# A change to a kernel

A Trainium2 kernel in raw Bass. Each change is traced through the code before it is run; then its result is given, and at the end why.

## The inputs

From the reference program:

~~~python
kernel_name = 'mk_prb_d1_jaxref_r8_7be27f'
_drawn_inputs = setup_inputs
def setup_inputs(seed: int=0):
    np.random.seed(seed)
    _w = jnp.asarray
    def _L0_attn_setup():
        import jax, jax.numpy as jnp
        import numpy as np
        N, L, D_IN, H, HD, D_OUT = (4, 256, 128, 16, 64, 128)
        DIM = H * HD
        key = jax.random.key(seed)
        ks = jax.random.split(key, 5)
        s_in = 1.0 / np.sqrt(D_IN)
        s_d = 1.0 / np.sqrt(DIM)
        return {'data': jax.random.normal(ks[0], (N, L, D_IN), jnp.float32), 'W_qkv': jax.random.uniform(ks[1], (D_IN, 3 * DIM), jnp.float32, -s_in, s_in), 'b_qkv': jax.random.uniform(ks[2], (3 * DIM,), jnp.float32, -s_in, s_in), 'W_out': jax.random.uniform(ks[3], (DIM, D_OUT), jnp.float32, -s_d, s_d), 'b_out': jax.random.uniform(ks[4], (D_OUT,), jnp.float32, -s_d, s_d)}
    _L0_attn_in = _L0_attn_setup()
    def _L0_ffn_setup():
        import jax, jax.numpy as jnp
        import numpy as np
        from jax import lax
        T, B, I, M, O = (32, 64, 128, 128, 128)
        def _xavier(key, shape):
            fan_out, fan_in = shape
            limit = float(np.sqrt(6.0 / (fan_in + fan_out)))
            return jax.random.uniform(key, shape, jnp.float32, -limit, limit)
        key = jax.random.key(seed)
        ks = jax.random.split(key, 9)
        x = jax.random.normal(ks[0], (T, B, I), jnp.float32)
        return {'x': x, 'wf': _xavier(ks[1], (M, I)), 'uf': _xavier(ks[2], (M, M)), 'bf': jnp.zeros((M,), jnp.float32), 'wi': _xavier(ks[3], (M, I)), 'ui': _xavier(ks[4], (M, M)), 'bi': jnp.zeros((M,), jnp.float32), 'wc': _xavier(ks[5], (M, I)), 'uc': _xavier(ks[6], (M, M)), 'bc': jnp.zeros((M,), jnp.float32), 'wo': _xavier(ks[7], (O, I)), 'uo': _xavier(ks[8], (O, M)), 'bo': jnp.zeros((O,), jnp.float32), 'in_c': jnp.zeros((M,), jnp.float32)}
    _L0_ffn_in = _L0_ffn_setup()
    _d = {'L0_attn_data': _L0_attn_in['data'], 'L0_attn_W_qkv': _L0_attn_in['W_qkv'], 'L0_attn_b_qkv': _L0_attn_in['b_qkv'], 'L0_attn_W_out': _L0_attn_in['W_out'], 'L0_attn_b_out': _L0_attn_in['b_out'], 'L0_ffn_wf': _L0_ffn_in['wf'], 'L0_ffn_uf': _L0_ffn_in['uf'], 'L0_ffn_bf': _L0_ffn_in['bf'], 'L0_ffn_wi': _L0_ffn_in['wi'], 'L0_ffn_ui': _L0_ffn_in['ui'], 'L0_ffn_bi': _L0_ffn_in['bi'], 'L0_ffn_wc': _L0_ffn_in['wc'], 'L0_ffn_uc': _L0_ffn_in['uc'], 'L0_ffn_bc': _L0_ffn_in['bc'], 'L0_ffn_wo': _L0_ffn_in['wo'], 'L0_ffn_uo': _L0_ffn_in['uo'], 'L0_ffn_bo': _L0_ffn_in['bo'], 'L0_ffn_in_c': _L0_ffn_in['in_c']}
    _x0 = _d['L0_attn_data']
    _d['L0_attn_data'] = jax.random.normal(jax.random.fold_in(jax.random.key(seed), 1), (8, 512, 128), dtype=_x0.dtype)
    del _x0
    return _d
def setup_inputs(seed=0):
    import zlib
    import numpy as np
    out = dict(_drawn_inputs(seed))
    spreads = {'L0_ffn_bf': (0.0, 0.736),
     'L0_ffn_bi': (0.0, 0.698),
     'L0_ffn_bc': (0.0, 0.1),
     'L0_ffn_bo': (0.0, 0.1),
     'L0_ffn_in_c': (0.0, 0.8)}
    factors = {'L0_attn_W_qkv': 3.775, 'L0_attn_b_out': 3.666}
    for name, (base, spread) in spreads.items():
        noise = np.random.default_rng([zlib.crc32(name.encode()), seed]).standard_normal(out[name].shape)
        drawn = base * np.exp(spread * noise) if base else spread * noise
        out[name] = jnp.asarray(drawn.astype(out[name].dtype))
    for name, factor in factors.items():
        out[name] = (out[name] * factor).astype(out[name].dtype)
    return out
~~~

## The kernel

This version passes the check below. Parts that the changes do not touch are left out, as marked.

~~~python
import concourse.bass as bass
from concourse import mybir
from contextlib import ExitStack
def build_block(nc, data, W_qkv, b_qkv, W_out, b_out, wf, uf, bf, wi, ui, bi, wc, uc, bc, wo, uo, bo, in_c, out):
    f32 = mybir.dt.float32
    f32r = mybir.dt.float32r
    ALU = mybir.AluOpType
    ACT = mybir.ActivationFunctionType
    AX = mybir.AxisListType
    P = 128
    N, L, D = data.shape
    DIM = W_qkv.shape[1] // 3
    PAIRS = DIM // P
    HD = P // 2
    TB = L // P
# ... lines 16 to 18 left out
    STRETCHES = PAIRS // 2
    BIASES = 3 * PAIRS + 6
    B_V, B_OUT, B_F, B_I, B_C, B_O, IN_C = 2 * PAIRS, 3 * PAIRS, 25, 26, 27, 28, 29
# ... lines 22 to 27 left out
    with ctx:
# ... lines 29 to 34 left out
        bcol = sb("bcol", [P, 32])
        bhalf = sb("bhalf", [P, 2])
        bfin = sb("bfin", [P, 1])
        probs = sb("probs", [P, 2, 2, TB, L])
        XH = sb("XH", [P, N, L], f32r)
        XL = sb("XL", [P, N, L], f32r)
        WH = sb("WH", [P, 3 * DIM], f32r)
        WL = sb("WL", [P, 3 * DIM], f32r)
        WO = sb("WO", [P, PAIRS, D])
        VALL = sb("VALL", [P, TB, DIM])
        XSH = sb("XSH", [P, L], f32r)
        XSL = sb("XSL", [P, L], f32r)
# ... lines 47 to 59 left out
        AT = sb("AT", [P, PAIRS, L])
        OT = sb("OT", [P, L])
        TG = sb("TG", [P, L])
        RES = sb("RES", [P, TB, D])
# ... lines 64 to 68 left out
        TM = sb("TM", [4 * TB, P])
        epst = sb("epst", [P, 1])
        spare = sb("spare", [P, 2])
        stats = sb("stats", [P, N, TB, 6])
        std = sb("std", [P, N, TB])
        mv = sb("mv", [P, N, TB, 2])
        rstd = sb("rstd", [P, N, TB])
        x_all = AT[:, :, :].rearrange("p n (b d) -> p n b d", d=D)
        W_raw = probs[:, 0, :, :, :].rearrange("p a b l -> p (a b l)")[:, 0:3 * DIM]
        w_raw = probs[:, 1, 0, 0:2, :].rearrange("p b (w i) -> p (b w) i", w=4)
        brow = probs[0:32, 1, 0, 2, 0:P]
        gw_half = [probs[:, 1, 1, k, :].rearrange("p (w m) -> p w m", m=P) for k in range(2)]
        state, tf, tg = OT[:, :], RES[:, :, :].rearrange("p b d -> p (b d)"), TG[:, :]
        st = ctx.enter_context(nc.psum_tensor("st", [P, 2, 2, L], f32))
# ... lines 83 to 89 stand in the diff
        value_banks = [pv[:, :], misc[:, :]]
        GATES = (0, 2, 1)
        gate_banks = [pv[:, :], mx[:, 1, :], misc[:, :]]
        x_bank = mx[:, 0, :]
        w_banks = [pv[:, :], misc[:, :]]
        passed_sp = sem("passed_sp")
        ld_x0 = sem("ld_x0")
        ld_b, ld_w, ld_wo = sem("ld_b"), sem("ld_w"), sem("ld_wo")
        ld_x = [sem("ld_x12"), sem("ld_x34"), sem("ld_x57")]
        ld_W = [sem("ld_Wq"), sem("ld_Wk"), sem("ld_Wv")]
        id0, id1, ones_set, pads_set, pads_nm, eps_set = sem("id0"), sem("id1"), sem("ones_set"), sem("pads_set"), sem("pads_nm"), sem("eps_set")
        bias_tr, bias_col, bias_half, bias_fold, bias_fin = (sem("bias_tr"), sem("bias_col"), sem("bias_half"),
                                                             sem("bias_fold"), sem("bias_fin"))
        gw_tr, gw_raw, gw_hi, gw_lo = sem("gw_tr"), sem("gw_raw"), sem("gw_hi"), sem("gw_lo")
# ... lines 104 to 112 left out
        q_done, k_done, v_done, den_done, o_done, tr_done = (
            sem("q_done"), sem("k_done"), sem("v_done"), sem("den_done"), sem("o_done"), sem("tr_done"))
        st_done, mx_done, pv_done = sem("st_done"), sem("mx_done"), sem("pv_done")
        v_evac, q_hi, k_hi, exp_done, pv_evac, o_evac = (
            sem("v_evac"), sem("q_hi"), sem("k_hi"), sem("exp_done"),
            sem("pv_evac"), sem("o_evac"))
        q_lo, k_lo, red_done, max_turned, tm_done, den_used, r16_done, rd_done, out_done = (
            sem("q_lo"), sem("k_lo"), sem("red_done"), sem("max_turned"), sem("tm_done"), sem("den_used"), sem("r16_done"),
            sem("rd_done"), sem("out_done"))
# ... lines 122 to 130 left out
        def unnormalised(first, s):
            return AT[:, s % PAIRS, :] if first or s % PAIRS >= 2 else PV2[:, s % PAIRS, :]
        def placed(n, j):
            return (STRETCHES * n + j + 1) * 32
        def batches(eng, step):
            step(0, True, False)
            with eng.Fori(1, N - 1) as n:
                step(n, False, False)
            step(N - 1, False, True)
        block = ctx.enter_context(nc.Block())
        @block.sync
        def _(sp):
# ... lines 143 to 149 left out
            sp.dma_start(WO[:, :, :], Wo_v).then_inc(ld_wo, 16)
            sp.dma_start(x_all[:, 3:5, :, :], data_t[:, 3:5, :, :]).then_inc(ld_x[1], 16)
            sp.dma_start(x_all[:, 5:N, :, :], data_t[:, 5:N, :, :]).then_inc(ld_x[2], 16)
            def stage_x(n):
                sp.wait_ge(xl_done, n + 1 if isinstance(n, int) else N)
                sp.dma_start(XSH[:, :].bitcast(f32), XH[:, n, :].bitcast(f32)).then_inc(d_xs, 16)
                sp.dma_start(XSL[:, :].bitcast(f32), XL[:, n, :].bitcast(f32)).then_inc(d_xs, 16)
# ... lines 157 to 163 left out
            def place_max(n, j):
                sp.wait_ge(tm_done, STRETCHES * n + j + 1)
                sp.sem_inc(passed_sp, 1)
                for h in range(2):
                    sp.dma_start(MROW[AUX[h], :, :].bitcast(f32).rearrange("p a (b j) -> p (a b) j", j=P),
                                 TM[2 * TB * h:2 * TB * h + 2 * TB, :]).then_inc(d_m, 16)
            def place_first(a, copied, landed):
                sp.wait_ge(copied, 1)
                for h in range(2):
                    sp.dma_start(MROW[AUX[h], a, :].bitcast(f32).rearrange("p (b j) -> p b j", j=P),
                                 TM[2 * TB * h + TB * a:2 * TB * h + TB * (a + 1), :]).then_inc(landed, 16)
# ... lines 175 to 178 left out
            def step(n, first, last):
                for j in range(STRETCHES):
                    if not first:
                        spread_divisors(n, j)
                    if j == 0 and not first:
                        sp.wait_ge(state_lo, N + 1)
                        sp.dma_start(RES[:, :, :], data_t[:, n - 1, :, :]).then_inc(d_res, 16)
                    if j == 1 and not last:
                        sp.wait_ge(v_done, 8 * n + 8)
                        sp.wait_ge(q_done, 8 * n + 8)
# ... lines 189 to 201 left out
            sp.dma_start(RES[:, :, :], data_t[:, N - 1, :, :]).then_inc(d_res, 16)
            sp.wait_ge(out_done, N)
            sp.dma_start(out_t[:, N - 1, :, :], RES[:, :, :]).then_inc(out_rows, 16)
            sp.wait_ge(out_rows, 16 * N)
        @block.gpsimd
        def _(pool):
# ... lines 208 to 224 left out
            def standardise(n):
                pool.wait_ge(rstd_done, 2 if n < 3 else 3)
                for b in range(TB):
                    nc.gpsimd.tensor_scalar(x_all[:, n, b, :], x_all[:, n, b, :], mv[:, n, b, 0:1], rstd[:, n, b:b + 1],
                                            ALU.subtract, ALU.mult).then_inc(xn_done, 1)
            def lo_gates(k):
                pool.wait_ge(gw_raw, k + 1)
                pool.wait_ge(gw_hi, k + 1)
# ... lines 233 to 239 left out
            def normalise(n, t, s, first=False):
                pool.wait_ge(rd_done, t + 1)
                pool.wait_ge(pv_evac, t + 1)
                if not first and s % PAIRS == 0:
                    pool.wait_ge(o_done, n)
                nc.gpsimd.tensor_tensor(AT[:, s % PAIRS, :], unnormalised(first, s), RD[:, s % 2, :],
                                        ALU.mult).then_inc(norm_done, 1)
            def first_sum(n, j, t, s, first):
# ... lines 248 to 253 left out
                nc.gpsimd.tensor_tensor(PSUMK[:, s % 2, :, :], e[:, :, 0, :], e[:, :, 1, :], ALU.add).then_inc(sum_part, 1)
            def second_sum(t, s):
                pool.wait_ge(exp_done, 4 * t + 3)
                pool.wait_ge(sum_part, 2 * t + 1)
                nc.gpsimd.tensor_tensor(PSUMK[:, s % 2, :, :], PSUMK[:, s % 2, :, :], probs[:, s % 2, :, 2, :],
                                        ALU.add).then_inc(sum_part, 1)
            def third_sum(t, s):
                pool.wait_ge(exp_done, 4 * t + 4)
                pool.wait_ge(sum_part, 2 * t + 2)
                nc.gpsimd.tensor_tensor(PSUMK[:, s % 2, :, :], PSUMK[:, s % 2, :, :], probs[:, s % 2, :, 3, :],
                                        ALU.add).then_inc(sum_done, 1)
            def step(n, first, last):
                for j in range(STRETCHES):
# ... lines 267 to 269 left out
                    for k in range(2):
# ... lines 271 to 273 left out
                        if first and s + k + 2 < N:
# ... lines 275 to 280 left out
                    elif not first:
# ... lines 282 to 285 left out
        def _(act):
            act.dma_start(brow[0:3 * PAIRS, :], b_qkv.rearrange("(c r) -> c r", r=P)).then_inc(ld_b, 16)
            for i, v in enumerate((b_out, bf, bi, bc, bo, in_c)):
                act.dma_start(brow[B_OUT + i:B_OUT + i + 1, :], v.rearrange("(a r) -> a r", a=1)).then_inc(ld_b, 16)
            act.wait_ge(eps_set, 1)
            nc.scalar.activation(spare[:, 0:1], epst[:, :], ACT.Sqrt)
            def deviation(n0, n1):
                act.wait_ge(bn_done, TB * n1)
                nc.scalar.activation(std[:, n0:n1, :], mv[:, n0:n1, :, 1], ACT.Sqrt, bias=epst[:, :]).then_inc(std_done, 1)
            def hi_x(n):
                act.wait_ge(xt_done, n + 1)
                nc.scalar.copy(XH[:, n, :], x_bank).then_inc(xh_done, 1)
# ... lines 298 to 300 left out
            def tanh_gate(s, k):
                g = GATES[k]
                act.wait_ge(gate_done, 3 * s + k + 1)
                nc.scalar.activation(tg if g == 2 else gate_banks[k], gate_banks[k], ACT.Tanh,
                                     bias=bcol[:, B_C:B_C + 1] if g == 2 else bhalf[:, g:g + 1],
                                     scale=1.0 if g == 2 else 0.5).then_inc(t_done, 1)
            def hi_state(step, source=misc[:, :]):
                act.wait_ge(state_done, step + 1)
                nc.scalar.copy(DH[:, :], source).then_inc(state_hi, 1)
            def keep_state(s):
                act.wait_ge(state_done, s + 2)
                nc.scalar.copy(state, misc[:, :]).then_inc(state_kept, 1)
            def tanh_h(n):
                act.wait_ge(h_done, n + 1)
                nc.scalar.activation(OT[:, :], misc[:, :], ACT.Tanh, bias=bcol[:, B_O:B_O + 1]).then_inc(ht_done, 1)
            def hi_q(t, s, source):
                act.wait_ge(q_done, t + 1)
                wait(act, st_done, 4 * t - 12)
                nc.scalar.activation(QH[:, s % 4, :], source, ACT.Identity,
                                     bias=bcol[:, s % PAIRS:s % PAIRS + 1]).then_inc(q_hi, 1)
            def hi_k(t, s, source):
                act.wait_ge(k_done, t + 1)
                wait(act, st_done, 4 * t - 12)
                nc.scalar.activation(KH[:, s % 4, :], source, ACT.Identity,
                                     bias=bcol[:, PAIRS + s % PAIRS:PAIRS + s % PAIRS + 1]).then_inc(k_hi, 1)
            def evac_v(projected, half, tb, source):
                act.wait_ge(v_done, projected)
                nc.scalar.copy(VALL[:, tb, half * L:(half + 1) * L], source).then_inc(v_evac, 1)
            def evac_pv(n, t, s):
                act.wait_ge(pv_done, t + 1)
                start = isinstance(n, int) and n == 0
                if start:
                    act.wait_ge(xt_done, s % PAIRS + 1)
                elif s in (0, 1):
                    act.wait_ge(norm_done, t - 7)
                elif s == 2:
# ... lines 337 to 345 left out
            def hi_gates(k):
                act.wait_ge(gw_tr, k + 1)
                nc.scalar.mul(gw_half[k], w_banks[k].rearrange("p (w m) -> p w m", m=P),
                              0.5 if k else 1.0).then_inc(gw_raw, 1)
                nc.scalar.mul(gwH[:, 4 * k:4 * k + 4, :], w_banks[k].rearrange("p (w m) -> p w m", m=P),
                              0.5 if k else 1.0).then_inc(gw_hi, 1)
            deviation(0, 1)
            hi_weights(0)
            hi_x(0)
            act.wait_ge(bias_tr, 1)
            nc.scalar.copy(bcol[:, 0:BIASES], misc[:, 0:BIASES]).then_inc(bias_col, 1)
            hi_weights(1)
            hi_state(0, state)
            hi_q(0, 0, first_q[0])
            hi_k(0, 0, first_k[0])
            hi_weights(2)
            hi_q(1, 1, first_q[1])
            hi_k(1, 1, first_k[1])
# ... lines 364 to 374 stand in the diff
            def evac_values(t, j):
                for k in range(2):
                    evac_v(6 + t, 1 if j < 2 else 0, 2 * (j % 2) + k, value_banks[k])
            def recur(s):
                tanh_gate(s, 0)
                if s + 1 < N:
                    hi_x(s + 1)
                tanh_gate(s, 1)
                tanh_gate(s, 2)
            def step(n, first, last):
                for j in range(STRETCHES):
                    s, t = 2 * j, 8 * n + 2 * j
                    ahead = not (last and j >= 2)
                    if not (first and j == 0):
                        evac_pv(n, t - 1, s - 1)
                    exps(t, s, 0)
                    exps(t, s, 1)
                    if first and j == 0:
                        hi_q(2, 2, first_q[2])
                        hi_k(2, 2, first_k[2])
                    exps(t, s, 2)
                    if first and j > 0:
                        evac_values(t, j)
                    exps(t, s, 3)
# ... lines 399 to 404 stand in the diff
                        recur(s)
                    for u in range(TB):
                        exps(t + 1, s + 1, u)
                    if first:
                        keep_state(s)
                        hi_state(s + 1)
                    if ahead:
                        if not first:
                            evac_values(t, j)
                        for k in range(2):
                            hi_q(t + 4 + k, s + 4 + k, q_banks[k])
# ... lines 416 to 422 stand in the diff
                    if first:
                        keep_state(s + 1)
                        hi_state(s + 2)
                    evac_pv(n, t, s)
                    if first and j == 0:
                        deviation(3, N)
            batches(act, step)
# ... lines 430 to 442 stand in the diff
            def standardise(n):
                dve.wait_ge(rstd_done, 1)
                for b in range(TB):
                    nc.vector.tensor_scalar(x_all[:, n, b, :], x_all[:, n, b, :], mv[:, n, b, 0:1], rstd[:, n, b:b + 1],
                                            ALU.subtract, ALU.mult).then_inc(xn_done, 1)
            def lo_weights(i):
                dve.wait_ge(wh_done, i + 1)
                nc.vector.tensor_tensor(WL[:, i * DIM:(i + 1) * DIM], W_raw[:, i * DIM:(i + 1) * DIM],
                                        WH[:, i * DIM:(i + 1) * DIM], ALU.subtract).then_inc(wl_done[i], 1)
            def lo_x(n):
                dve.wait_ge(xh_done, n + 1)
                nc.vector.tensor_tensor(XL[:, n, :], x_bank, XH[:, n, :], ALU.subtract).then_inc(xl_done, 1)
            def lo_state(step, source=misc[:, :]):
                dve.wait_ge(state_hi, step + 1)
                nc.vector.tensor_tensor(DL[:, :], source, DH[:, :], ALU.subtract).then_inc(state_lo, 1)
            def forget(s):
                dve.wait_ge(t_done, 3 * s + 1)
                wait(dve, state_kept, s)
                nc.vector.scalar_tensor_tensor(tf, gate_banks[0], 1.0, state, ALU.add, ALU.mult).then_inc(ab_done, 1)
            def admit(s):
                dve.wait_ge(t_done, 3 * s + 3)
                nc.vector.scalar_tensor_tensor(misc[:, :], misc[:, :], 1.0, tg, ALU.add, ALU.mult).then_inc(ab_done, 1)
            def update(s):
                dve.wait_ge(ab_done, 2 * s + 2)
                nc.vector.scalar_tensor_tensor(misc[:, :], tf, 0.5, misc[:, :], ALU.mult, ALU.add).then_inc(state_done, 1)
            def lo_k(t, s, source):
                dve.wait_ge(k_hi, t + 1)
                nc.vector.scalar_tensor_tensor(KL[:, s % 4, :], source,
                                               bcol[:, PAIRS + s % PAIRS:PAIRS + s % PAIRS + 1],
                                               KH[:, s % 4, :], ALU.add, ALU.subtract).then_inc(k_lo, 1)
            def lo_q(t, s, source):
                dve.wait_ge(q_hi, t + 1)
                nc.vector.scalar_tensor_tensor(QL[:, s % 4, :], source, bcol[:, s % PAIRS:s % PAIRS + 1],
                                               QH[:, s % 4, :], ALU.add, ALU.subtract).then_inc(q_lo, 1)
            def maxima(t, s, b, turned=0):
                wait(dve, max_turned, turned)
                dve.wait_ge(mx_done, 4 * t + b + 1)
                nc.vector.tensor_reduce(NM[:, 0:4 * TB].rearrange("p (h a b) -> p h a b", h=2, a=2)[:, :, s % 2, b],
                                        mx[:, :, :], AX.X, ALU.max, negate=True).then_inc(red_done, 1)
            def take_max(count):
                dve.wait_ge(max_turned, count + 1)
                wait(dve, d_m, 32 * count)
                nc.vector.tensor_copy(TM[:, :], mx[0:4 * TB, 0, 0:P]).then_inc(tm_done, 1)
# ... lines 486 to 505 left out
            def join(n, last=False):
                dve.wait_ge(o_done, n + 1)
                dve.wait_ge(ht_done, n + 1)
                nc.vector.scalar_tensor_tensor(OT[:, :], (mx[:, 0, :] if last else mx[:, 1, :]), bfin[:, :], OT[:, :], ALU.add,
                                               ALU.add).then_inc(o_evac, 1)
            def finish(n):
                dve.wait_ge(tr_done, n + 1)
                dve.wait_ge(d_res, 16 * n + 16)
                nc.vector.tensor_tensor(RES[:, :, :], misc[:, :].rearrange("p (b d) -> p b d", d=D), RES[:, :, :],
                                        ALU.add).then_inc(out_done, 1)
            moments(0)
            invert(0, 0, 1)
            standardise(0)
            lo_x(0)
            lo_weights(1)
            dve.wait_ge(bias_col, 1)
            nc.vector.tensor_scalar(bhalf[:, :], bcol[:, B_F:B_F + 2], 0.5, None, ALU.mult).then_inc(bias_half, 1)
            nc.vector.tensor_scalar(state, bcol[:, IN_C:IN_C + 1].to_broadcast([P, L]), 2.0, None,
                                    ALU.mult).then_inc(state_done, 1)
            moments(1)
            moments(2)
            maxima(0, 0, 0)
            lo_q(0, 0, first_q[0])
            maxima(0, 0, 1)
            lo_k(0, 0, first_k[0])
# ... lines 531 to 553 stand in the diff
                    ahead = not (last and j >= 2)
                    coming = not (last and j == 3)
                    if first and j == 0:
                        maxima(2, 2, 0, 1)
                        lo_q(3, 3, first_q[3])
                        maxima(2, 2, 1)
                        lo_k(3, 3, first_k[3])
                    elif coming:
                        maxima(t + 2, s + 2, 0, STRETCHES * n + j + 1)
                        for b in range(1, TB):
                            maxima(t + 2, s + 2, b)
                    if first:
# ... lines 566 to 578 stand in the diff
                        lo_state(s + 1)
                    if coming:
                        maxima(t + 3, s + 3, 3)
                    if ahead:
# ... lines 583 to 596 stand in the diff
                        for a in range(2):
# ... lines 598 to 612 stand in the diff
                        divisors(t + 1, s + 1, st[:, 0, 0, :], PAIRS)
                    else:
                        invert_four(n, j)
                    if first and j == 0:
                        invert(2, 3, N)
            batches(dve, step)
            dve.wait_ge(pv_done, 8 * N)
            dve.wait_ge(rd_done, 8 * N)
            nc.vector.tensor_tensor(AT[:, PAIRS - 1, :], misc[:, :], RD[:, 1, :], ALU.mult).then_inc(last_norm, 1)
            join(N - 1, True)
            finish(N - 1)
        @block.tensor
        def _(pe):
            def product(dst, terms):
# ... lines 627 to 630 left out
            def turn_x(n):
                pe.wait_ge(xn_done, TB * n + TB)
                for b in range(TB):
                    last = nc.tensor.transpose(x_bank[:, b * P:(b + 1) * P], x_all[:, n, b, :], ident[:, :])
                last.then_inc(xt_done, 1)
            def recurrence(g, n, done, at, dst=misc):
                for i, (stationary, moving) in enumerate([(gwH[:, g, :], XH[:, n, :]), (gwL[:, g, :], XH[:, n, :]),
                                                          (gwH[:, g, :], XL[:, n, :]), (gwH[:, 4 + g, :], DH[:, :]),
# ... lines 639 to 644 left out
            def project(n, s, column, done, dst):
                nn = n + s // PAIRS
                c = slice(column + (s % PAIRS) * P, column + (s % PAIRS) * P + P)
                product(dst[:, :], [(WH[:, c], XH[:, nn, :]), (WL[:, c], XH[:, nn, :]),
                                     (WH[:, c], XL[:, nn, :])]).then_inc(done, 1)
# ... lines 650 to 661 left out
            def project_pair(s, k, t, slots):
                groups = []
                for column, dst in ((0, q_banks[k]), (DIM, k_banks[k])):
                    c = slice(column + (s % PAIRS) * P, column + (s % PAIRS) * P + P)
# ... lines 666 to 670 left out
                pair_of_halves(groups, slots, p_half, (q_done, k_done))
            def project_values(t, j, slots, staged):
                half, tb = 1 if j < 2 else 0, 2 * (j % 2)
                c = slice(2 * DIM + half * L, 2 * DIM + (half + 1) * L)
                groups = []
                for k in range(2):
                    b = slice((tb + k) * P, (tb + k + 1) * P)
                    groups.append((value_banks[k], [(XSH[:, b], WH[:, c]), (XSL[:, b], WH[:, c]), (XSH[:, b], WL[:, c])]))
                if 0 in slots:
                    wait(pe, pv_evac, t)
                    if j == 2:
                        pe.wait_ge(d_xs, staged)
                if 3 in slots:
                    pe.wait_ge(v_half, t + 2)
                pair_of_halves(groups, slots, v_half, (v_done, v_done))
            def project_v(half, tb, hi=XSH, lo=XSL, dst=misc):
                c = slice(2 * DIM + half * L, 2 * DIM + (half + 1) * L)
                b = slice(tb * P, (tb + 1) * P)
                product(dst[:, :], [(hi[:, b], WH[:, c]), (lo[:, b], WH[:, c]),
                                    (hi[:, b], WL[:, c])]).then_inc(v_done, 1)
            def score_maxima(t, s, b):
                if b == 0:
                    pe.wait_ge(q_hi, t + 1)
                    pe.wait_ge(k_hi, t + 1)
                wait(pe, red_done, 4 * t + b)
                for h in range(2):
                    last = nc.tensor.matmul(mx[:, h, :], QH[OWN[h], s % 4, b * P:(b + 1) * P], KH[OWN[h], s % 4, :],
                                            start=True, stop=True)
                last.then_inc(mx_done, 1)
# ... lines 700 to 702 left out
            def scores(n, t, s, u, parts=range(4)):
                b = slice(u * P, (u + 1) * P)
                terms = ((KH, QH), (KH, QL), (KL, QH))
                if 0 in parts:
                    wait(pe, exp_done, 4 * t + u - 1)
                for i in parts:
                    if i < 3:
                        k, q = terms[i]
                        for h in range(2):
                            nc.tensor.matmul(st[:, u % 2, h, :], k[OWN[h], s % 4, b], q[OWN[h], s % 4, :],
                                             start=(i == 0), stop=False)
                    else:
                        if u == 0 and isinstance(n, int) and n == 0 and s < 2:
                            pe.wait_ge(d_m if s else d_first, 32)
                        elif u == 0 and s % 2 == 0:
                            pe.wait_ge(d_m, placed(n, s // 2))
                        for h in range(2):
                            last = nc.tensor.matmul(st[:, u % 2, h, :], ONEROW[OWN[h], :], MROW[OWN[h], s % 2, :],
                                                    start=False, stop=True)
                        last.then_inc(st_done, 1)
            def values(n, t, s, blocks=range(TB)):
                for kb in blocks:
                    for h in range(2):
                        last = nc.tensor.matmul(value_banks[s % 2][OWN[h], :],
                                                VALL[:, kb, s * P + h * HD:s * P + (h + 1) * HD],
                                                probs[:, s % 2, h, kb, :], start=(kb == 0), stop=(kb == TB - 1))
                    if kb == TB - 1:
# ... lines 730 to 743 left out
            def project_out(dst, pairs=range(PAIRS)):
                for c in pairs:
                    last = nc.tensor.matmul(dst, WO[:, c, :], AT[:, c, :], start=(c == 0), stop=(c == PAIRS - 1))
                if c == PAIRS - 1:
                    last.then_inc(o_done, 1)
            def turn_out(n):
                pe.wait_ge(o_evac, n + 1)
                for b in range(TB):
                    last = nc.tensor.transpose(misc[:, b * P:(b + 1) * P], OT[:, b * P:(b + 1) * P], ident[:, :])
# ... lines 753 to 760 left out
                nc.tensor.matmul(mx[0:HD, 0, 0:P], NM[:, :], ident[:, :], start=True, stop=True).then_inc(first_turned, 1)
            turn_x(0)
            pe.wait_ge(ld_b, 16 * 7)
            nc.tensor.transpose(misc[:, 0:BIASES], brow[0:BIASES, :], ident[0:BIASES, 0:BIASES]).then_inc(bias_tr, 1)
            pe.wait_ge(xl_done, 1)
            pe.wait_ge(wl_done[0], 1)
            project(0, 0, 0, q_done, first_q[0])
            pe.wait_ge(wl_done[1], 1)
            project(0, 0, DIM, k_done, first_k[0])
            project(0, 1, 0, q_done, first_q[1])
            score_maxima(0, 0, 0)
            project(0, 1, DIM, k_done, first_k[1])
            score_maxima(0, 0, 1)
            pe.wait_ge(bias_col, 1)
# ... lines 775 to 792 stand in the diff
            pe.wait_ge(pads_set, 4)
            pe.wait_ge(d_xs, 32)
            def gates(s, evacuated):
                pe.wait_ge(xl_done, s + 1)
                recurrence(0, s, gate_done, s, gate_banks[0])
                pe.wait_ge(red_done, evacuated)
                if s + 1 < N:
                    turn_x(s + 1)
                recurrence(2, s, gate_done, s, gate_banks[1])
                recurrence(1, s, gate_done, s, gate_banks[2])
            def step(n, first, last):
                for j in range(STRETCHES):
                    s, t = 2 * j, 8 * n + 2 * j
                    ahead = not (last and j >= 2)
                    coming = not (last and j == 3)
                    if first and j == 0:
                        pe.wait_ge(first_tm, 1)
                        score_maxima(1, 1, 0)
                        pe.wait_ge(q_lo, 1)
                        pe.wait_ge(k_lo, 1)
# ... lines 813 to 830 stand in the diff
                        pe.wait_ge(exp_done, 3)
                        project(0, 3, 0, q_done, first_q[3])
# ... lines 833 to 844 stand in the diff
                        pe.wait_ge(q_lo, 4)
                        pe.wait_ge(k_lo, 4)
                        scores(0, 1, 1, 0)
                        pe.wait_ge(t_done, 2)
                        pe.wait_ge(xl_done, 2)
                        score_maxima(2, 2, 2)
                        scores(0, 1, 1, 1)
                        score_maxima(2, 2, 3)
                        scores(0, 1, 1, 2)
                        score_maxima(3, 3, 0)
                        scores(0, 1, 1, 3)
                        score_maxima(3, 3, 1)
                    elif coming:
# ... lines 858 to 860 left out
                        elif j == 2:
                            pe.wait_ge(o_evac, n)
                        score_maxima(t + 2, s + 2, 0)
                        pe.wait_ge(q_lo, t + 4)
                        pe.wait_ge(k_lo, t + 4)
                    if not (first and j == 0):
                        scores(n, t, s, 0)
                    if first and j == 0:
                        pass
                    elif first:
                        scores(n, t, s, 1, (0, 1, 2))
                        score_maxima(t + 2, s + 2, 1)
                        scores(n, t, s, 1, (3,))
                        project_values(t, j, (0, 1, 2), 64)
                        scores(n, t, s, 2, (0, 1))
                        score_maxima(t + 2, s + 2, 2)
                        scores(n, t, s, 2, (2, 3))
                        project_values(t, j, (3, 4, 5), 0)
                        scores(n, t, s, 3, (0, 1))
                        score_maxima(t + 2, s + 2, 3)
                        scores(n, t, s, 3, (2, 3))
                        pe.wait_ge(v_evac, 6 + t)
                        gates(s, 4 * (t + 3))
                        scores(n, t + 1, s + 1, 0)
                        pe.wait_ge(t_done, 3 * s + 2)
                        pe.wait_ge(xl_done, s + 2)
                        score_maxima(t + 3, s + 3, 0)
                        scores(n, t + 1, s + 1, 1)
                        scores(n, t + 1, s + 1, 2)
                        scores(n, t + 1, s + 1, 3, (0, 1))
                        score_maxima(t + 3, s + 3, 1)
                        scores(n, t + 1, s + 1, 3, (2, 3))
                    else:
                        staged = 32 * n + 64
                        pe.wait_ge(four_turned, fours(n, j) - 1)
                        scores(n, t, s, 1)
                        if coming:
                            score_maxima(t + 2, s + 2, 1)
                        if ahead:
                            project_values(t, j, (0,), staged)
                        scores(n, t, s, 2)
                        scores(n, t, s, 3, (0, 1))
                        if coming:
                            score_maxima(t + 2, s + 2, 2)
                        if ahead:
                            project_values(t, j, (1,), staged)
                        scores(n, t, s, 3, (2, 3))
                        scores(n, t + 1, s + 1, 0)
                        if coming:
                            score_maxima(t + 2, s + 2, 3)
                        if ahead:
                            project_values(t, j, (2,), staged)
                        scores(n, t + 1, s + 1, 1)
                        scores(n, t + 1, s + 1, 2, (0, 1))
                        if coming:
                            score_maxima(t + 3, s + 3, 0)
                        scores(n, t + 1, s + 1, 2, (2, 3))
                        if ahead:
                            project_values(t, j, (3,), staged)
                        scores(n, t + 1, s + 1, 3)
                        if coming:
                            score_maxima(t + 3, s + 3, 1)
                    if ahead:
                        project_pair(s + 4, 0, t, (0, 1, 2))
                        if not first:
                            project_values(t, j, (4, 5), 0)
                        project_pair(s + 5, 1, t, (0, 1))
                    if coming:
                        score_maxima(t + 3, s + 3, 2)
                    if ahead:
                        project_pair(s + 5, 1, t, (2,))
                        project_pair(s + 4, 0, t, (3, 4, 5))
                        project_pair(s + 5, 1, t, (3, 4, 5))
                    if coming:
                        score_maxima(t + 3, s + 3, 3)
                    if first:
# ... lines 937 to 946 stand in the diff
                    if j == 2 and not first:
                        pe.wait_ge(v_evac, 6 + t) if ahead else pe.wait_ge(pv_evac, t)
                        turn_out(n - 1)
                    if last and j == 3:
                        pe.wait_ge(pv_evac, t)
                        recurrence(3, N - 1, h_done, N)
                        pe.wait_ge(norm_done, 8 * N - 4)
                        project_out(mx[:, 0, :], range(PAIRS - 4))
                        pe.wait_ge(norm_done, 8 * N - 2)
                        project_out(mx[:, 0, :], range(PAIRS - 4, PAIRS - 2))
                    if first:
                        pe.wait_ge(ab_done, 2 * s + 3)
                    elif ahead:
                        pe.wait_ge(v_evac, 6 + t)
# ... lines 961 to 963 left out
                    pe.wait_ge(v_evac, 8 * n + (4 if j < 2 else 8))
                    values(n, t, s, (0, 1))
                    if coming:
                        if first:
                            pe.wait_ge(xl_done, min(s + 3, N))
                        turn_max(t + 2)
                    values(n, t, s, (2, 3))
                    merged = not (first and j < 3) and not (last and j == 3)
                    if not merged:
                        if first:
                            pe.wait_ge(t_done, 3 * s + 5)
                        if coming:
                            pe.wait_ge(red_done, 4 * (t + 4))
                        sums(t, s, mx[:, 1, :])
# ... lines 978 to 984 stand in the diff
                    elif last and j == 3:
                        pe.wait_ge(ht_done, N)
                    pe.wait_ge(exp_done, 4 * t + 8)
                    if merged:
                        values(n, t + 1, s + 1, (0, 1))
                        if ahead:
                            pe.wait_ge(k_lo, t + 6)
                        four_sums(t)
                        values(n, t + 1, s + 1, (2, 3))
                    elif coming:
                        values(n, t + 1, s + 1, (0, 1))
                        pe.wait_ge(tm_done, STRETCHES * n + j + 2)
                        sums(t + 1, s + 1, mx[:, 0, :])
# ... lines 998 to 1002 left out
            pe.wait_ge(norm_done, 8 * N - 1)
            project_out(mx[:, 0, :], (PAIRS - 2,))
            pe.wait_ge(last_norm, 1)
            project_out(mx[:, 0, :], (PAIRS - 1,))
            turn_out(N - 1)
# ... lines 1008 to 1026 left out
~~~

## The check

Each version is built for the chip and then run in the instruction-level simulator with its race detector on. The run must end, and the outputs must be finite and agree with the reference within bounds. A version can fail by a data race, a semaphore race, a deadlock, NaN or inf, wrong values, a read of memory that it has not written, or a refusal by the build. The simulator fills memory that was never written with NaN and refuses most reads of bytes that still belong to an earlier tile.

## Change 1, to the kernel above

~~~diff
--- before.py
+++ after.py
@@ -83,7 +83,7 @@
         mx = ctx.enter_context(nc.psum_tensor("mx", [P, 2, L], f32))
         pv = ctx.enter_context(nc.psum_tensor("pv", [P, L], f32))
         misc = ctx.enter_context(nc.psum_tensor("misc", [P, L], f32))
-        first_v = [pv[:, :], misc[:, :], pv[:, :], misc[:, :]]
+        first_v = [misc[:, :], pv[:, :], misc[:, :], pv[:, :]]
         first_q = [st[:, 0, 0, :], st[:, 1, 0, :], pv[:, :], st[:, 0, 0, :]]
         first_k = [st[:, 0, 1, :], st[:, 1, 1, :], misc[:, :], st[:, 0, 1, :]]
         q_banks, k_banks = [st[:, 0, 0, :], st[:, 1, 0, :]], [st[:, 0, 1, :], st[:, 1, 1, :]]
@@ -364,11 +364,8 @@
             for k in range(2):
                 hi_gates(k)
             deviation(1, 3)
-            for tb in range(2):
-                evac_v(tb + 1, 0, tb, first_v[tb])
             nc.scalar.activation(spare[:, 1:2], epst[:, :], ACT.Exp)
-            for tb in range(2, TB):
-                evac_v(tb + 1, 0, tb, first_v[tb])
+            evac_v(1, 0, 0, first_v[0])
             act.wait_ge(bias_half, 1)
             for i in range(3):
                 act.wait_ge(wl_done[i], 1)
@@ -399,6 +396,8 @@
                     if first and j == 0:
                         hi_q(3, 3, first_q[3])
                         hi_k(3, 3, first_k[3])
+                        for tb in range(1, TB):
+                            evac_v(tb + 1, 0, tb, first_v[tb])
                         evac_values(t, j)
                         act.wait_ge(gw_lo, 2)
                     if first:
@@ -416,7 +415,7 @@
                             hi_k(t + 4 + k, s + 4 + k, k_banks[k])
                     if first:
                         recur(s + 1)
-                    if j == 0 and not first:
+                    if j == 1 and not first:
                         tanh_h(n - 1)
                     if last and j == 3:
                         tanh_h(N - 1)
@@ -430,13 +429,17 @@
         @block.vector
         def _(dve):
             nc.vector.memset(epst[:, :], EPS).then_inc(eps_set, 1)
-            def moments(n):
+            def spread(n, blocks=range(TB)):
                 dve.wait_ge(ld_x[(n - 1) // 2 if n < 5 else 2] if n else ld_x0, 16)
-                for b in range(TB):
+                for b in blocks:
                     nc.vector.bn_stats(stats[:, n, b, :], x_all[:, n, b, :]).then_inc(bn_part, 1)
+            def aggregate(n):
                 for b in range(TB):
                     dve.wait_ge(bn_part, TB * n + b + 1)
                     nc.vector.bn_aggr(mv[:, n, b, :], stats[:, n, b, :]).then_inc(bn_done, 1)
+            def moments(n):
+                spread(n)
+                aggregate(n)
             def invert(k, n0, n1):
                 dve.wait_ge(std_done, k + 1)
                 nc.vector.reciprocal(rstd[:, n0:n1, :], std[:, n0:n1, :]).then_inc(rstd_done, 1)
@@ -531,23 +534,24 @@
             maxima(0, 0, 2)
             lo_q(1, 1, first_q[1])
             maxima(0, 0, 3)
+            dve.wait_ge(bias_fold, 1)
+            nc.vector.tensor_tensor(bfin[:, :], pv[:, 0:1], bcol[:, B_OUT:B_OUT + 1], ALU.add).then_inc(bias_fin, 1)
             dve.wait_ge(first_turned, 1)
             nc.vector.tensor_copy(TM[:, :], mx[0:4 * TB, 0, 0:P]).then_inc(first_tm, 1)
             lo_k(1, 1, first_k[1])
-            dve.wait_ge(bias_fold, 1)
-            nc.vector.tensor_tensor(bfin[:, :], pv[:, 0:1], bcol[:, B_OUT:B_OUT + 1], ALU.add).then_inc(bias_fin, 1)
             invert(1, 1, 3)
             maxima(1, 1, 0)
             lo_state(0, state)
             maxima(1, 1, 1)
-            moments(3)
-            moments(4)
+            spread(3, (0, 1))
             maxima(1, 1, 2)
             lo_q(2, 2, first_q[2])
             maxima(1, 1, 3)
             lo_k(2, 2, first_k[2])
             dve.wait_ge(d_first, 32)
             take_max(0)
+            spread(3, (2, 3))
+            aggregate(3)
             def step(n, first, last):
                 for j in range(STRETCHES):
                     s, t = 2 * j, 8 * n + 2 * j
@@ -566,13 +570,20 @@
                         forget(s)
                         lo_x(s + 1)
                         if j == 0:
-                            moments(5)
+                            moments(4)
                         admit(s)
                         update(s)
                     if first and j == 0:
                         maxima(2, 2, 2)
+                        spread(5, (0, 1))
                         maxima(2, 2, 3)
-                    if coming:
+                        spread(5, (2, 3))
+                        maxima(3, 3, 0)
+                        aggregate(5)
+                        maxima(3, 3, 1)
+                        spread(6, (0, 1))
+                        maxima(3, 3, 2)
+                    elif coming:
                         for b in range(TB - 1):
                             maxima(t + 3, s + 3, b)
                     if first:
@@ -583,14 +594,13 @@
                         for k in range(2):
                             lo_q(t + 4 + k, s + 4 + k, q_banks[k])
                             lo_k(t + 4 + k, s + 4 + k, k_banks[k])
+                            if j == 2 and not first and k == 0:
+                                finish(n - 1)
                     if first:
                         forget(s + 1)
                         if s + 2 < N:
                             lo_x(s + 2)
                         admit(s + 1)
-                    if first and j == 0:
-                        for m in range(6, N):
-                            moments(m)
                     if not first and j != 1 and coming:
                         take_max(STRETCHES * n + j + 1)
                     if not first:
@@ -598,15 +608,20 @@
                             fill_divisors(n, j, t, a)
                     if j == 1 and not first:
                         join(n - 1)
-                    if j == 2 and not first:
+                    if j == 2 and not first and not ahead:
                         finish(n - 1)
                     if first or j == 1:
                         take_max(STRETCHES * n + j + 1)
                     if first:
                         update(s + 1)
+                        if j == 0:
+                            spread(6, (2, 3))
+                            aggregate(6)
                         lo_state(s + 2)
                     if first and j < 3:
                         divisors(t, s, mx[:, 1, :], t + 1)
+                        if j == 0:
+                            moments(7)
                         divisors(t + 1, s + 1, mx[:, 0, :], t + 2)
                     elif last and j == 3:
                         divisors(t, s, mx[:, 1, :], PAIRS - 1)
@@ -775,18 +790,22 @@
             for k in range(2):
                 turn_gates(k)
             score_maxima(0, 0, 2)
+            def fold_bias(pairs):
+                for c in pairs:
+                    last = nc.tensor.matmul(pv[:, 0:1], WO[:, c, :], bcol[:, B_V + c:B_V + c + 1],
+                                            start=(c == 0), stop=(c == PAIRS - 1))
+                if c == PAIRS - 1:
+                    last.then_inc(bias_fold, 1)
+            pe.wait_ge(ld_wo, 16)
+            pe.wait_ge(gw_hi, 1)
+            pe.wait_ge(gw_raw, 1)
+            fold_bias(range(4))
+            score_maxima(0, 0, 3)
+            fold_bias(range(4, PAIRS))
             pe.wait_ge(wl_done[2], 1)
-            for tb in range(2):
-                pe.wait_ge(gw_hi, tb + 1)
-                pe.wait_ge(gw_raw, tb + 1)
-                project_v(0, tb, XH[:, 0, :], XL[:, 0, :], first_v[tb])
-            score_maxima(0, 0, 3)
-            pe.wait_ge(ld_wo, 16)
-            pe.wait_ge(v_evac, 1)
-            for c in range(PAIRS):
-                last = nc.tensor.matmul(pv[:, 0:1], WO[:, c, :], bcol[:, B_V + c:B_V + c + 1],
-                                        start=(c == 0), stop=(c == PAIRS - 1))
-            last.then_inc(bias_fold, 1)
+            pe.wait_ge(gw_hi, 2)
+            pe.wait_ge(gw_raw, 2)
+            project_v(0, 0, XH[:, 0, :], XL[:, 0, :], first_v[0])
             pe.wait_ge(pads_nm, 1)
             turn_first()
             pe.wait_ge(ones_set, 1)
@@ -813,18 +832,16 @@
                         scores(0, 0, 0, 0, (0, 1, 2))
                         pe.wait_ge(q_lo, 2)
                         pe.wait_ge(k_lo, 2)
-                        scores(0, 0, 0, 1, (0, 1, 2))
+                        scores(0, 0, 0, 1, (0,))
+                        score_maxima(1, 1, 1)
+                        scores(0, 0, 0, 1, (1, 2))
                         pe.wait_ge(bias_fin, 1)
-                        project_v(0, 2, XH[:, 0, :], XL[:, 0, :], first_v[2])
-                        score_maxima(1, 1, 1)
-                        pe.wait_ge(v_evac, 2)
-                        project_v(0, 3, XH[:, 0, :], XL[:, 0, :], first_v[3])
+                        project(0, 2, 0, q_done, first_q[2])
                         scores(0, 0, 0, 0, (3,))
                         scores(0, 0, 0, 1, (3,))
-                        pe.wait_ge(v_evac, TB)
-                        project(0, 2, 0, q_done, first_q[2])
+                        score_maxima(1, 1, 2)
+                        pe.wait_ge(v_evac, 1)
                         project(0, 2, DIM, k_done, first_k[2])
-                        score_maxima(1, 1, 2)
                         scores(0, 0, 0, 2)
                         score_maxima(1, 1, 3)
                         scores(0, 0, 0, 3)
@@ -833,12 +850,17 @@
                         project(0, 3, DIM, k_done, first_k[3])
                         turn_max(0)
                         pe.wait_ge(q_lo, 3)
+                        project_v(0, 1, XH[:, 0, :], XL[:, 0, :], first_v[1])
                         pe.wait_ge(k_lo, 3)
-                        project_values(0, 0, (0, 1, 2), 64)
+                        project_v(0, 2, XH[:, 0, :], XL[:, 0, :], first_v[2])
                         pe.wait_ge(tm_done, 1)
                         score_maxima(2, 2, 0)
+                        pe.wait_ge(v_evac, 2)
+                        project_v(0, 3, XH[:, 0, :], XL[:, 0, :], first_v[3])
+                        pe.wait_ge(v_evac, 4)
+                        project_values(0, 0, (0, 1, 2), 64)
+                        score_maxima(2, 2, 1)
                         project_values(0, 0, (3, 4, 5), 0)
-                        score_maxima(2, 2, 1)
                         pe.wait_ge(v_evac, 6)
                         pe.wait_ge(gw_lo, 2)
                         gates(0, 10)
@@ -937,10 +959,9 @@
                         pe.wait_ge(ab_done, 2 * s + 2)
                         pe.wait_ge(state_kept, s + 1)
                         gates(s + 1, 4 * (t + 4))
-                    if j == 0 and not first:
+                    if j == 1 and not first:
                         pe.wait_ge(v_evac, 6 + t)
                         recurrence(3, n - 1, h_done, N)
-                    if j == 1 and not first:
                         pe.wait_ge(red_done, 4 * (t + 4))
                         pe.wait_ge(norm_done, 8 * n)
                         project_out(mx[:, 1, :])
@@ -978,7 +999,7 @@
                     if first:
                         pe.wait_ge(state_lo, s + 3)
                         pe.wait_ge(state_kept, s + 2)
-                    elif j == 0:
+                    elif j == 1:
                         pe.wait_ge(ht_done, n)
                     elif j == 2:
                         pe.wait_ge(out_done, n)
~~~

### Trace

1. Hunks in order.
 - `first_v` becomes misc, pv, misc, pv.
 - ACT: only `evac_v(1, ...)` stays before the batches; the other three go after `hi_k(3, 3, ...)`.
 - ACT: `tanh_h(n - 1)` moves from j == 0 to j == 1.
 - DVE: `moments` splits into `spread` and `aggregate`; the `bfin` add goes before the `first_tm` copy; moments 3 to 7 are redistributed.
 - DVE: the t+3 maxima are unrolled for the first stretch, the rest becoming `elif coming`.
 - DVE: `finish(n - 1)` moves between the two `lo_k` calls at j == 2 when `ahead`.
 - PE: `fold_bias` goes before the value projections; `project_v` 1 to 3 move late in stretch 0; `project(0, 2, ...)` moves up.
 - PE: `recurrence(3, n - 1, h_done, N)` and the `ht_done` wait move to j == 1.

2. Preamble, pv. `turn_gates(0)` fills `w_banks[0]` = pv, and `hi_gates(0)` reads it twice, raising `gw_raw` and `gw_hi`. PE waits for both at 1 before `fold_bias(range(4))`. Its operands are covered by `ld_wo` 16 and the earlier `bias_col` 1. `score_maxima(0, 0, 3)` falls inside the open group, but it writes mx, another bank, and the Trainium skill confines `first_mm` clearing to one bank. `fold_bias(range(4, 8))` ends with c = 7 and raises `bias_fold`; the first call ends with c = 3 and does not.

3. Preamble, misc. `project_v(0, 0)` writes misc after `gw_hi` 2 and `gw_raw` 2, so both reads of `w_banks[1]` are over. The bias transposes there were copied under `bias_col`. `evac_v(1, 0, 0, first_v[0])` reads misc at `v_done` 1. Matched.

4. Does the earlier `bias_fold` wait on DVE make a cycle? DVE has already issued `maxima(0, 0, 3)`; PE reaches the end of `fold_bias` needing only `red_done` 3, WO and the gate copies. ACT's gate copies need `gw_tr`. Nothing in that chain needs `first_tm`. It closes.

5. Stretch 0, PE banks. `project(0, 2, 0, ..., first_q[2])` writes pv after `bias_fin` 1, so the `bfin` read is done. `project(0, 2, DIM, ..., first_k[2])` writes misc after `v_evac` 1, so value block 0 is out. The old `v_evac, TB` wait went with blocks 1 to 3, no longer projected before this point.
 `project_v(0, 1)` writes pv after `q_lo` 3; `lo_q(2, 2)` waits for `q_hi` 3, so both readers are done. `project_v(0, 2)` writes misc after `k_lo` 3, the same argument. `project_v(0, 3)` overwrites pv after `v_evac` 2, which is block 1 copied out. `project_values(0, 0, ...)` takes pv and misc after `v_evac` 4. `gates(0, 10)` follows `v_evac` 6. Each reuse has its wait.

6. Can ACT supply these in time? Its order is exps 0 and 1, `hi_q(2)`, `hi_k(2)`, exps 2 and 3, `hi_q(3)`, `hi_k(3)`, `evac_v` 2, 3, 4, then `evac_values`.
 - PE raises `q_done` 3, then `st_done` 1 and 2, then `k_done` 3; exps 2 and 3 follow.
 - `project(0, 3, ...)` comes after `exp_done` 3, giving `q_done` 4 and `k_done` 4 before `project_v(0, 1)`. So ACT passes `hi_k(3)` and reaches `evac_v(2)` at `v_done` 2.
 - DVE gives `q_lo` 3 after `maxima(1, 1, 2)`, whose scores PE issues right after the part-3 scores. `d_first` 32 needs the `first_tm` copy.
 - `tm_done` 1 needs `turn_max(0)`, issued before these projections. `lo_q(3, 3)` needs `q_hi` 4, ahead of the moved copies.
 No cycle appears.

7. The counts. `v_done` and `v_evac` are 1, then 2 to 4, then 6 from `evac_values`: the old totals. `values` at stretch 0 waits for `v_evac` 4, covering all half-0 blocks of VALL. `gates(0, 10)` wants maxima of t=2, b=0 and 1, which DVE does before `forget(0)`.

8. The statistics. `bn_part` runs 0, 1, 2; 3 in two pieces; 4; 5 in two pieces; 6 in two pieces; 7. `aggregate(5)` waits for 21 to 24 when exactly 24 have been issued; `aggregate(6)` 25 to 28 after both pieces. Each `spread` waits for its own load. Order within the counter is thus by n, and `bn_done` 12 and 32 retain their meanings.
 Could x be overwritten before its statistics? Pool's standardise of 3 onward waits for `rstd_done` 3, from `invert(2, 3, N)` after `moments(7)`. `evac_pv` into AT waits for `xt_done`, later still.

9. Does `deviation(3, N)` hang? ACT waits for `bn_done` 32 after `evac_pv(0, 0, 0)`. DVE issues `moments(7)` after `divisors(0, ...)`, which needs `sums(0, ...)`; the printed PE waits on that path are `t_done` 5, `red_done` 16 and evacuations, which ACT and DVE passed earlier. `divisors(1, ...)` follows and also uses only exps already issued. The pool lines are omitted, but DVE's invert already stood behind both divisors. This closes.

10. Maxima. For the first stretch t+3 = 3, and the unrolled calls are b = 0, 1, 2, with b = 3 left to the later line. The `elif` serves every other coming stretch. PE's `score_maxima(3, 3, 0)` needs `red_done` 12, supplied by `maxima(2, 2, 3)`.

11. Move of `recurrence(3)`. At n=1, j=1, t=10: PE waits for `v_evac` 16; the first batch ends at 12 and stretches j=0 and 1 add 2 each, so 16. misc is then free. `tanh_h(0)` waits for `h_done` 1 and reads misc into OT; PE's next misc write, `values(n, t + 1, ...)`, is behind `ht_done` n at j == 1. At j == 0 misc is guarded by the `elif ahead` wait for `v_evac` 6 + t. `join(n - 1)` at j == 1 waits for `o_done` n and `ht_done` n. At n=7 the h count reaches 7, then 8 from the last stretch. OT's previous transposes precede the recurrence on PE, whose matmuls complete in program order by the Trainium skill.
 Does ACT block itself? `tanh_h` stands after `hi_q` and `hi_k`, and PE issues the recurrence after those projections and before needing `ht_done`. No.

12. `finish(n - 1)` between pairs. DVE waits there for `tr_done` n. PE reaches `turn_out(n - 1)` after both pairs and `score_maxima(t + 3, s + 3, 3)`, needing `red_done` up to b=2, already given, `v_evac` 6 + t from ACT, and `o_evac` n from j == 1. None needs `lo_q(t + 5)`. The internal waits of `project_pair` are omitted; the printed path asks for nothing from the second pair's subtraction. `d_res` 16n is still awaited. The last batch has `ahead` false at j == 2 and takes the old place, so each n finishes once.

13. All suspicions close. The riskiest new access is `project_v(0, 1)` into pv while query 2 was there; `pe.wait_ge(q_lo, 3)` closes it. The largest remaining doubt is a cycle through omitted waits around `finish`. The forecast is a pass.

Verdict before the run: it passes the check (chance of passing: 87 in 100).

### Result

The version passed the check. It also gave the right result on a Trainium2 chip.

## Why change 1 passed

A near version failed with a data race:

~~~text
PsumBankConflict: PSUM bank conflict (core 0): PE WRITE(st) and the earlier DVE READ(st) both use PSUM bank 3, partitions 0-31, and nothing orders them: the earlier instruction is DVE instruction #44 and engine PE is only synchronized with DVE instructions through #43.
[cut]
~~~

From that version to this one:

~~~diff
--- before.py
+++ after.py
@@ -831,8 +831,8 @@
                         pe.wait_ge(k_lo, 1)
                         scores(0, 0, 0, 0, (0, 1, 2))
+                        pe.wait_ge(q_lo, 2)
+                        pe.wait_ge(k_lo, 2)
                         scores(0, 0, 0, 1, (0,))
                         score_maxima(1, 1, 1)
-                        pe.wait_ge(q_lo, 2)
-                        pe.wait_ge(k_lo, 2)
                         scores(0, 0, 0, 1, (1, 2))
                         pe.wait_ge(bias_fin, 1)
~~~

The place most easily broken is the split of `scores(0, 0, 0, 1, (0, 1, 2))`. Its part 0 opens a group in `st[:, 1, h, :]`, and `st[:, 1, 1, :]` is also `first_k[1]`, which `lo_k(1, 1, first_k[1])` reads on DVE. Counting `st` from bank 0, that slice is bank 3, the bank in the message.

Here `pe.wait_ge(q_lo, 2)` and `pe.wait_ge(k_lo, 2)` stand before `scores(0, 0, 0, 1, (0,))`, so the readers of `first_q[1]` and `first_k[1]` have finished. `lo_k` itself waits for `k_hi`, which covers ACT's earlier read.

The near version issues part 0 before those two waits. PE's latest tie to DVE is then `first_tm`, raised by the `TM` copy. Counted from one without the waits, that copy is the 43rd instruction of the printed DVE code, and `lo_k(1, 1, first_k[1])` just after it is the 44th. These are the message's #43 and #44, and bank 3 is `first_k[1]`. `lo_q(1, 1, first_q[1])` stands before the copy, so `first_tm` already covers it.

The kernel before the change kept both waits ahead of all three parts. The deciding rule is the Trainium skill's PSUM page: two engines on one bank and quadrant must be ordered by a semaphore. The message applies it. The near version on the chip: not run.

The trace in hindsight. The right forecast did not rest on the place that the near version breaks. Steps 1 and 5 never treat the split of `scores(0, 0, 0, 1, ...)` or its waits for `q_lo` 2 and `k_lo` 2; step 5 follows the pv and misc reuses, and its counts hold.

Step 9 is false in "also uses only exps already issued": before `sums(1, ...)` PE also waits for `state_lo` 3, `state_kept` 2 and `tm_done` 2. DVE and ACT supply these earlier, so its conclusion stands. Its list of the printed PE waits before `sums(0, ...)` is also incomplete: it leaves out, among others, `ab_done` 3 and `xl_done` 3, which DVE raises in `forget(1)` and `lo_x(2)`, before `divisors(0, ...)`.

Steps 6, 9, 11 and 12 rest partly on left-out bodies (`turn_max`, the pool sums, `recurrence`, `project_pair`). The pass settles the doubt about a cycle around `finish`.

To carry over. When a matmul group is split so that its opening part moves or stands alone, check that the waits for the last readers of that PSUM bank still precede the opening part, since it already writes the bank.
